# A change to a kernel

A Trainium2 kernel in raw Bass. Each change is traced through the code before it is run; then its result is given, and at the end why.

## The inputs

From the reference program:

~~~python
kernel_name = 'mk_xattn_seq_d4_seqx_r4_a7ee6d'
~~~

The reference program's inputs, by name, type and shape:

~~~text
x: float32 [16, 100, 256]
ctx_1024: float32 [16, 361, 256]
mask_BxS2_bf1: bool [16, 361]
L0_xattn_wq: float32 [256, 256]
L0_xattn_bq: float32 [256]
L0_xattn_wk: float32 [256, 256]
L0_xattn_bk: float32 [256]
L0_xattn_wv: float32 [256, 256]
L0_xattn_bv: float32 [256]
L0_xattn_wo: float32 [256, 256]
L0_xattn_bo: float32 [256]
L0_xattn_ln1_g: float32 [256]
L0_xattn_ln1_b: float32 [256]
L0_xattn_ln2_g: float32 [256]
L0_xattn_ln2_b: float32 [256]
L0_xattn_w1: float32 [256, 1024]
L0_xattn_b1: float32 [1024]
L0_xattn_w2: float32 [1024, 256]
L0_xattn_b2: float32 [256]
L1_xattn_wq: float32 [256, 1024]
L1_xattn_wk: float32 [256, 1024]
L1_xattn_wv: float32 [256, 1024]
L1_xattn_wo: float32 [1024, 256]
L1_xattn_norm_w: float32 [256]
L2_xattn_Wq: float32 [256, 1024]
L2_xattn_Wk: float32 [256, 1024]
L2_xattn_Wv: float32 [256, 1024]
L2_xattn_Wo: float32 [1024, 256]
L2_xattn_ln_gamma: float32 [256]
L2_xattn_ln_beta: float32 [256]
L3_xattn_Wq: float32 [256, 256]
L3_xattn_bq: float32 [256]
L3_xattn_Wk: float32 [256, 256]
L3_xattn_bk: float32 [256]
L3_xattn_Wv: float32 [256, 256]
L3_xattn_bv: float32 [256]
L3_xattn_Wo: float32 [256, 256]
L3_xattn_bo: float32 [256]
L3_xattn_gq: float32 [256]
L3_xattn_betaq: float32 [256]
L3_xattn_gkv: float32 [256]
L3_xattn_betakv: float32 [256]
~~~

## The kernel

This version passes the check below. Parts that the changes do not touch are left out, as marked.

~~~python
import concourse.bass as bass
from concourse import mybir
from contextlib import ExitStack
fp32 = mybir.dt.float32
f32r = mybir.dt.float32r
u8 = mybir.dt.uint8
ALU = mybir.AluOpType
ACT = mybir.ActivationFunctionType
AX = mybir.AxisListType
B, SQ, SK, E, H = 16, 100, 361, 256, 16
KE = E // 128
KV_TILES = -(-SK // 128)
KV_ROWS = [min(128, SK - 128 * t) for t in range(KV_TILES)]
SKP = 128 * KV_TILES
SKE = SK + SK % 2
# ... lines 16 to 27 left out
def build(nc, a, consts, out):
    stack = ExitStack()
    with stack:
# ... lines 31 to 114 left out
        NZ = {k: sem("narrow_" + k) for k in
             ("made", "scored", "maxed", "exped", "turned", "unloaded_even", "unloaded_odd",
# ... lines 117 to 128 left out
        def narrow_layer(nm):
# ... lines 130 to 158 left out
            def jobs_at(s, q):
                a_, b_ = [], []
                even = s % 2 == 0
                if q == 0:
                    if s >= 2:
                        a_.append(("O", s - 2, 0))
# ... lines 165 to 170 left out
                elif q == 1 and s <= B:
                    if s == 0:
                        a_.append(("B", 0, 0))
                    else:
                        a_.append(("P1", s - 1, 0))
# ... lines 176 to 178 left out
                elif q == 2 and s <= B:
                    if s:
                        a_.append(("N", s - 1, 0))
                    if s + 1 < B:
                        a_.append(("V", s + 1, 0))
# ... lines 184 to 189 left out
                elif q == 3 and s <= B:
                    if s:
                        a_.append(("M", s - 1, 0))
                    if s + 1 < B:
                        a_.append(("V", s + 1, 1))
# ... lines 195 to 200 left out
                return a_, b_
            SLOTS = [(s, q) for s in range(B + 1) for q in range(NSLOT)] + [(B + 1, 0)]
            ctx0, ctx1 = [[("C", n, k) for k in range(KE)] if first else [] for n in range(2)]
            FIRST = ([("W", 0, 0)] + ctx0 + [("W", 0, 1), ("K", 0, 0), ("K", 0, 1), ("X", 0, 0)] + [("Q", 0, t) for t in range(4)]
# ... lines 205 to 207 left out
            order = FIRST + [k for sl in SLOTS for part in jobs_at(*sl) for k in part if k[0] != "P1"]
            job_no = {k: n for n, k in enumerate(order)}
            assert len(job_no) == len(order)
            def taken(key):
                kind, s, n = key
                return {"K": lambda: (Z["k_low"], 2 * s + n + 1), "V": lambda: (Z["v_taken"], 2 * s + n + 1),
                        "C": lambda: (Z["c_low"], KE * s + n + 1), "X": lambda: (Z["x_low"], s // 2 + 1),
                        "Q": lambda: (Z["q_low"], 2 * s + n + 1), "P": lambda: (Z["po_taken"], s + 1),
                        "N": lambda: (Z["scaled"], s + 1), "M": lambda: (Z["o_taken"], s + 1), "O": lambda: (Z["added"], s + 1),
                        "B": lambda: (Z["bo_made"], 1), "W": lambda: (Z["biased"], n + 1)}[kind]()
            def bank(key):
                return PJ[job_no[key] % 2]
            with nc.Block() as block:
                @block.sync
                def _(sp):
# ... lines 223 to 264 left out
                    if first:
# ... lines 266 to 268 left out
                        sp.wait_ge(Z["made"], job_no["W", 0, 1] + 1)
                        load_weights(sp, "ffn")
                    for s in range(B):
                        if not first and s + 2 < B:
                            sp.wait_ge(Z["made"], job_no["V", s, 1] + 1)
# ... lines 274 to 293 left out
                def _(pe):
                    def begin(key):
                        n = job_no[key]
                        if n >= 2:
                            pe.wait_ge(*taken(order[n - 2]))
                        return PJ[n % 2]
                    def product3(dst, pairs):
# ... lines 301 to 303 left out
                        last.then_inc(Z["made"], 1)
# ... lines 305 to 309 left out
                    def biases(key):
# ... lines 311 to 325 left out
                        last.then_inc(Z["made"], 1)
                    def context_turn(key):
# ... lines 328 to 332 left out
                        last.then_inc(Z["made"], 1)
# ... lines 334 to 339 left out
                    def values(key):
# ... lines 341 to 351 left out
                        last.then_inc(Z["made"], 1)
                    def query_turn(key):
# ... lines 354 to 360 left out
                        last.then_inc(Z["made"], 1)
# ... lines 362 to 367 left out
                    def weigh(key, half):
# ... lines 369 to 373 left out
                        dst = begin(key) if half == 0 else bank(key)
# ... lines 375 to 380 left out
                        if half:
                            last.then_inc(Z["made"], 1)
                    def normal_turn(key):
# ... lines 384 to 388 left out
                        last.then_inc(Z["made"], 1)
                    def output_turn(key):
# ... lines 391 to 395 left out
                        last.then_inc(Z["made"], 1)
                    def project(key):
# ... lines 398 to 402 left out
                        last.then_inc(Z["made"], 1)
                    def output_bias(key):
# ... lines 405 to 409 left out
                        last.then_inc(Z["made"], 1)
                    def job(key):
                        {"W": biases, "C": context_turn, "K": keys, "V": values, "X": query_turn, "Q": queries, "P1": lambda k: weigh(("P",) + k[1:], 0), "P": lambda k: weigh(k, 1), "N": normal_turn,
                         "M": output_turn, "O": project, "B": output_bias}[key[0]](key)
# ... lines 414 to 440 left out
                    for key in FIRST:
                        job(key)
                    for s, q in SLOTS:
                        a_, b_ = jobs_at(s, q)
# ... lines 445 to 449 left out
                        for key in a_:
                            job(key)
                        if 1 <= g <= NSLOT * B:
                            turn(g - 1, 1)
                        for key in b_:
                            job(key)
                @block.scalar
                def _(act):
# ... lines 458 to 476 left out
                    def evict(key, dst, src, done, **kw):
                        act.wait_ge(Z["made"], job_no[key] + 1)
                        nc.scalar.activation(dst, src, ACT.Identity if "bias" in kw else ACT.Copy, **kw).then_inc(Z[done], 1)
                    def keys(key):
# ... lines 481 to 485 left out
                        evict(key, KS[:, s % 2, 0, t, :], bank(key)[:, 0:SKE], "k_high", bias=BIAS[:, t:t + 1], scale=1.0)
                    def values(key):
                        _, s, n = key
                        if n == 0:
                            evict(key, VN[:, s % 2, 0:2, :, 0:16], bank(key)[:, 0:2 * E].rearrange("p (t h d) -> p t h d", t=2, h=H), "v_taken")
                        else:
                            evict(key, VN[0:KV_ROWS[2], s % 2, 2, :, 0:16], bank(key)[0:KV_ROWS[2], 0:E].rearrange("p (h d) -> p h d", h=H), "v_taken")
                    def context(key):
# ... lines 494 to 496 left out
                        evict(key, CTH2[:, s % 2, k, 0:SK], bank(key)[:, 0:SK], "c_high")
                    def queries(key):
# ... lines 499 to 501 left out
                        evict(key, QA[:, s // 2 % 2, t, :], bank(key)[:, 0:2 * SQ], "q_high", bias=BIAS[:, 4 + t:5 + t], scale=1.0)
                    def job(key):
                        kind, s, n = key
                        if kind == "K":
                            keys(key)
                        elif kind == "V":
                            values(key)
                        elif kind == "C":
                            context(key)
                        elif kind == "X":
                            evict(key, XTH[:, :, :].rearrange("p k n -> p (k n)"), bank(key)[:, 0:4 * SQ], "x_high")
                        elif kind == "Q":
                            queries(key)
                        elif kind == "P":
                            evict(key, PC[:, :], bank(key)[:, 0:4 * SQ], "po_taken")
                        elif kind == "M":
                            evict(key, OT[:, 0:KE, :].rearrange("p k n -> p (k n)"), bank(key)[:, 0:KE * SQ], "o_taken")
# ... lines 519 to 522 left out
                            act.wait_ge(Z["turned"], 2 * (g - 2) + j // 2 + 1)
                        nc.scalar.activation(P[:, (4 * g + j) % 8, 0:SK], PSB[0:SQ, j, 0:SK], ACT.Exp, bias=MX[:, s % 2, 4 * q + j:4 * q + j + 1],
                                             scale=1.0).then_inc(Z["exped"], 1)
                    def unload(g):
                        act.wait_ge(Z["turned"], 2 * g + 1)
                        if g >= QUADS:
                            act.wait_ge(Z["made"], job_no["P", (g - QUADS) // NSLOT, 0] + 1)
                        nc.scalar.activation(pt(g)[:, 0:2 * KV_TILES * SQ].rearrange("p (n c) -> p n c", n=2), PPB[:, :, 0:KV_TILES * SQ],
                                             ACT.Copy).then_inc(Z["unloaded_even"], 1)
                    split_high(0)
                    double(0)
                    for key in FIRST[:lead - 3]:
                        job(key)
                    split_high(2)
                    for key in FIRST[lead - 3:lead]:
                        job(key)
                    split_high(1)
                    for key in FIRST[lead:]:
                        job(key)
                    for s, q in SLOTS:
                        a_, b_ = jobs_at(s, q)
                        g = NSLOT * s + q
# ... lines 545 to 555 stand in the diff
                        for key in b_:
                            job(key)
                @block.vector
                def _(dve):
                    def split_low(c):
                        dve.wait_ge(Z["w_high"], PARTS.index(c) + 1)
                        at, n = ((WK, E), (WV, E), (WQ, 512))[c]
                        for k in range(KE):
                            src = RAWD[:, k, :] if c == 2 else raw(c, E)[:, k, :]
                            last = nc.vector.scalar_tensor_tensor(out=w(WL, at, n, k, 0, n), in0=src, scalar=GQ[:, k:k + 1] if c == 2 else col(nm + "cg", k),
                                                                  in1=w(WH, at, n, k, 0, n).bitcast(fp32), op0=ALU.mult, op1=ALU.subtract)
                        last.then_inc(Z["w_low"], 1)
                    def double(k):
                        dve.wait_ge(w_in[nm][2], 16)
                        nc.vector.tensor_copy(RAWD[:, k, :].rearrange("p (h u d) -> p h u d", h=H, u=2),
                                              raw(2, E)[:, k, :].rearrange("p (h d) -> p h d", h=H).unsqueeze(2).to_broadcast([128, H, 2, 16])
                                              ).then_inc(Z["doubled_odd"], 1)
                    def biases(key):
                        m = key[2]
                        dve.wait_ge(Z["made"], job_no[key] + 1)
                        at = VEC_COLS[nm + "bk"] + 4 * m
                        part = BIAS[:, 4 * m:4 * m + 4]
                        nc.vector.tensor_tensor(part, bank(key)[:, 4 * m:4 * m + 4], VEC[:, at:at + 4], ALU.add).then_inc(Z["biased"], 1)
# ... lines 579 to 590 left out
                    def normal(key):
                        s = key[1]
                        src = bank(key)[0:SQ, 0:512].rearrange("p (h r) -> p h r", h=H)
                        dve.wait_ge(Z["made"], job_no[key] + 1)
                        nc.vector.reciprocal(RDEN[:, :], src[:, :, 16]).then_inc(Z["inverse"], 1)
                        dve.wait_ge(Z["inverse"], s + 1)
                        if s:
                            dve.wait_ge(Z["made"], job_no["M", s - 1, 0] + 1)
                        nc.vector.tensor_tensor(ON[:, :].rearrange("p (h d) -> p h d", h=H), src[:, :, 0:16], RDEN[:, :].unsqueeze(2).to_broadcast([SQ, H, 16]),
                                                ALU.mult).then_inc(Z["scaled"], 1)
                    def finish(key):
                        s = key[1]
                        x = X[:, s, :]
                        dve.wait_ge(Z["made"], job_no[key] + 1)
                        dve.wait_ge(Z["out_biased"], s + 1)
                        nc.vector.tensor_tensor(x, bank(key)[0:SQ, 0:E], x, ALU.add).then_inc(Z["added"], 1)
                    def job(key):
                        kind, s, n = key
                        if kind == "K":
                            if s >= 2:
                                dve.wait_ge(strips_out[s % 2], 128 * (s // 2 - 1) + 64 * (n + 1))
                            biased_low(key, KS[:, s % 2, 1, n, :], KS[:, s % 2, 0, n, :], bank(key)[:, 0:SKE], BIAS[:, n:n + 1], "k_high", 2 * s + n + 1, "k_low")
                        elif kind == "Q":
                            biased_low(key, QB[:, s // 2 % 2, n, :], QA[:, s // 2 % 2, n, :], bank(key)[:, 0:2 * SQ], BIAS[:, 4 + n:5 + n], "q_high",
                                       2 * s + n + 1, "q_low")
                        elif kind == "C":
                            if s >= 2:
                                dve.wait_ge(kept_out[s % 2], 32 * (s // 2))
                            plain_low(key, CTL2[:, s % 2, n, 0:SK], CTH2[:, s % 2, n, 0:SK], bank(key)[:, 0:SK], "c_high", KE * s + n + 1, "c_low")
                        elif kind == "X":
                            plain_low(key, XTL[:, :, :].rearrange("p k n -> p (k n)"), XTH[:, :, :].rearrange("p k n -> p (k n)"), bank(key)[:, 0:4 * SQ],
                                      "x_high", s // 2 + 1, "x_low")
                        elif kind == "N":
                            normal(key)
                        elif kind == "O":
                            finish(key)
                        elif kind == "B":
                            dve.wait_ge(Z["made"], job_no[key] + 1)
                            if first:
                                dve.wait_ge(s_rows, 16 * len(row_src))
                            nc.vector.tensor_tensor(BO[:, :], bank(key)[0:SQ, 0:E], ROWS[:, 0 if first else 3, :], ALU.add).then_inc(Z["bo_made"], 1)
                        elif kind == "W":
                            biases(key)
# ... lines 634 to 638 left out
                    def unload(g):
                        dve.wait_ge(Z["turned"], 2 * g + 2)
                        if g >= QUADS:
                            dve.wait_ge(Z["made"], job_no["P", (g - QUADS) // NSLOT, 0] + 1)
# ... lines 643 to 668 left out
                    def x_norm(u):
                        dve.wait_ge(Z["x_rstd"], u // 2 + 1)
                        if u:
                            dve.wait_ge(Z["made"], job_no["X", u - 2, 0] + 1)
# ... lines 673 to 690 left out
                    for key in FIRST[:lead - 3]:
                        job(key)
                    x_norm(0)
                    dve.wait_ge(Z["gain"], 1)
                    split_low(2)
                    for key in FIRST[lead - 3:lead]:
                        job(key)
                    split_low(1)
                    x_stats(2)
                    x_moments(2)
                    for key in FIRST[lead:lead + 4]:
                        job(key)
                    if first:
                        for t in range(KV_TILES):
                            context_stats(2, t)
                        context_moments(2)
                    for key in FIRST[lead + 4:]:
                        job(key)
                    x_norm(2)
                    for s, q in SLOTS:
                        a_, b_ = jobs_at(s, q)
                        g = NSLOT * s + q
                        turns = 1 <= g <= NSLOT * B
                        if s < B:
# ... lines 715 to 726 stand in the diff
                                context_stats(s + 3, q)
                            else:
                                context_moments(s + 3)
                        if s % 2 and s + 3 < B:
                            if q == 1:
                                x_stats(s + 3)
                            elif q == 2:
                                x_moments(s + 3)
                            elif q == 3:
                                x_norm(s + 3)
                @block.gpsimd
                def _(pool):
                    def context_norm(s):
                        pool.wait_ge(Z["c_moments"], s + 1)
                        nc.gpsimd.tensor_scalar(EV[:, 0:KV_TILES], MV[:, 0:KV_TILES, 1], 1e-5, None, ALU.add).then_inc(Z["c_power"], 1)
                        pool.wait_ge(Z["c_power"], s + 1)
                        nc.gpsimd.tensor_tensor(RS[:, 0:KV_TILES], EV[:, 0:KV_TILES], HALF[:, 0:KV_TILES], ALU.pow).then_inc(Z["c_rstd"], 1)
                        pool.wait_ge(Z["c_rstd"], s + 1)
                        if s >= 2:
                            pool.wait_ge(Z["made"], job_no["C", s - 2, KE - 1] + 1)
                        for t, r in enumerate(KV_ROWS):
                            last = nc.gpsimd.tensor_scalar(CN[0:r, s % 2, t, :], CS[s % 2][0:r, t, :], MV[0:r, t, 0:1], RS[0:r, t:t + 1], ALU.subtract, ALU.mult)
# ... lines 749 to 777 left out
        def feed_forward():
            G = 4
            GS = G * SQ
# ... lines 781 to 792 left out
            T32 = local("T32", [128, KE, GS])
# ... lines 794 to 805 left out
            with nc.Block() as block:
# ... lines 807 to 873 left out
                def _(act):
# ... lines 875 to 877 left out
                    def gain(i, k):
# ... lines 879 to 881 left out
                        nc.scalar.activation(T32[:, k, :], turns[k][:, 0:GS], ACT.Identity, bias=col("b2n", k), scale=col("g2", k)).then_inc(Z["gained"], 1)
# ... lines 883 to 912 left out
                def _(dve):
# ... lines 914 to 933 left out
                    def split(i, k):
# ... lines 935 to 937 left out
                        nc.vector.tensor_copy(YH[:, i % 2, k, :], T32[:, k, :]).then_inc(Z["y_high"], 1)
                        dve.wait_ge(Z["y_high"], KE * i + k + 1)
                        nc.vector.tensor_tensor(YL[:, i % 2, k, :], T32[:, k, :], YH[:, i % 2, k, :].bitcast(fp32), ALU.subtract).then_inc(Z["y_low"], 1)
# ... lines 941 to 983 left out
        def wide_layers():
            NS, HP = 2 * B, H // 2
            NB, NT = 4, 3
# ... lines 987 to 989 left out
            Z = {k: sem("wide_" + k) for k in
                 ("made", "scored", "maxed", "exped", "turned", "unloaded_even", "unloaded_odd", "weighed",
# ... lines 992 to 995 left out
                  "copied", "shuffled", "rotated", "joined", "m_float", "m_tables", "w_high", "w_low", "padded")}
# ... lines 997 to 1008 left out
            T32 = local("T32", [128, NT, SKE])
            SH, AC = local("SH", [128, NB, SKE]), local("AC", [128, NB, SKE])
# ... lines 1011 to 1021 left out
            def rope(s):
                return s >= B
            def jobs_at(s, p):
                after_scores, after_turn = [], []
                if s + 1 < NS:
                    after_scores.append(("K", s + 1, p))
                if s % 2 and s + 1 < NS:
                    after_turn.append(("Q", s + 1, p))
                if s % 2 == 0 and p == 7 and s + 2 < NS:
# ... lines 1031 to 1035 left out
                if p == 5 and s < NS:
                    after_turn.append(("R", s, 0))
                if p in (2, 3, 4) and s < NS:
                    after_turn.append(("V", s, 3 + p - 2))
                if p in (6, 7) and s + 1 < NS:
                    after_turn.append(("V", s + 1, p - 6))
                if p == 0 and 0 < s < NS:
                    after_turn.append(("V", s, 2))
                return after_scores, after_turn
            SLOTS = [(s, p) for s in range(NS) for p in range(HP)] + [(NS, p) for p in range(6)]
            FIRST = [("X", 0, 0)] + [("K", 0, p) for p in range(HP)] + [("Q", 0, p) for p in range(HP)] + [("V", 0, c) for c in range(3)]
            job_no = {k: n for n, k in enumerate(FIRST + [k for sl in SLOTS for part in jobs_at(*sl) for k in part])}
            order = list(job_no)
            turn_no = {k: n for n, k in enumerate(k for k in job_no if k[0] in "KQ" and rope(k[1]))}
# ... lines 1050 to 1055 left out
            def turns_of(g):
                if not 0 <= g < HP * NS:
                    return []
                after_scores, after_turn = jobs_at(*divmod(g, HP))
                return [key for key in after_scores + after_turn if key in turn_no]
# ... lines 1061 to 1070 left out
            def bank(key):
                return BANKS[job_no[key] % 3]
            def taken(key):
                kind, s, n = key
                if kind in "KQ" and rope(s):
                    return Z["copied"], turn_no[key] + 1
# ... lines 1077 to 1083 left out
            with nc.Block() as block:
                @block.sync
                def _(sp):
# ... lines 1087 to 1093 left out
                    mask(B)
                    mask(B + 1)
                    sp.wait_ge(Z["w_low"], 5)
                    load_weights(sp, "L2")
                    for s in range(NS):
                        if s + 1 < NS:
                            sp.wait_ge(Z["c_low"], KE * (s + 1))
                            context(s + 1)
                        if rope(s) and s + 2 < NS:
                            sp.wait_ge(Z["m_tables"], s - B + 1)
                            mask(s + 2)
                        if s == B:
                            sp.wait_ge(Z["w_low"], len(CHUNKS))
                            load_weights(sp, "L3")
                        if s == B + 1:
                            sp.wait_ge(Z["added"], B)
                            sp.dma_start(WO[:, :].rearrange("p (t n) -> p t n", t=8),
                                         a["L2_xattn_Wo"].rearrange("(t p) n -> p t n", p=128)).then_inc(wo2_in, 16)
                @block.tensor
                def _(pe):
                    def begin(key):
# ... lines 1115 to 1120 stand in the diff
                        for n, (l, r) in enumerate(todo):
                            last = nc.tensor.matmul(dst, l, r, start=n == 0, stop=n == len(todo) - 1)
                        last.then_inc(Z["made"], 1)
                    def keys(key):
                        _, s, p = key
                        c = s % 3
                        pe.wait_ge(Z["c_low"], KE * (s + 1))
                        pe.wait_ge(Z["w_low"], chunks_needed(key))
                        product3(begin(key)[:, 0:SKE], [(w(WH, "K", k, 128 * p, 128 * p + 128), w(WL, "K", k, 128 * p, 128 * p + 128),
                                                         CTH2[:, c, k, :], CTL2[:, c, k, :]) for k in range(KE)])
                    def values(key):
                        _, s, n = key
                        part, t = divmod(n, KV_TILES)
                        r, c = KV_ROWS[t], s % 3
                        pe.wait_ge(Z["w_low"], chunks_needed(key))
                        product3(begin(key)[0:r, 0:512], [(CTH2[:, c, k, 128 * t:128 * t + r], CTL2[:, c, k, 128 * t:128 * t + r],
                                                           w(WH, "V", k, 512 * part, 512 * part + 512),
                                                           w(WL, "V", k, 512 * part, 512 * part + 512)) for k in range(KE)])
                    def query_turn(key):
                        s = key[1]
                        if rope(s):
# ... lines 1142 to 1145 left out
                        for k in range(KE):
                            for v in range(2):
                                src = X[:, s - B + v, :] if rope(s) else XN[:, v, :]
                                last = nc.tensor.transpose(dst[:, 2 * SQ * k + SQ * v:2 * SQ * k + SQ * v + SQ], src[:, 128 * k:128 * k + 128],
                                                           ident[0:SQ, 0:SQ])
                        last.then_inc(Z["made"], 1)
# ... lines 1152 to 1157 left out
                    def spread(key):
# ... lines 1159 to 1164 left out
                        last.then_inc(Z["made"], 1)
                    def project(key):
# ... lines 1167 to 1175 left out
                        last.then_inc(Z["made"], 1)
                    def job(key):
                        {"K": keys, "V": values, "X": query_turn, "Q": queries, "R": spread, "O": project}[key[0]](key)
                    def scores(s, p):
# ... lines 1180 to 1184 left out
                        if rope(s):
# ... lines 1186 to 1188 left out
                        if rope(s):
                            for n, r in halves:
                                nc.tensor.matmul(PS_[n][0:SQ, 0:SKE], FILL[r, :], MNEG[r, v, :], start=True, stop=False)
                        for m, (Q_, K_) in enumerate(((QH, KH), (QH, KL), (QL, KH))):
                            for n, r in halves:
                                last = nc.tensor.matmul(PS_[n][0:SQ, 0:SKE], Q_[r, p, q], K_[r, p, :], start=m == 0 and not rope(s), stop=m == 2)
# ... lines 1195 to 1219 left out
                    for key in FIRST:
                        job(key)
                    for s, p in SLOTS:
                        after_scores, after_turn = jobs_at(s, p)
                        g = HP * s + p
                        if s < NS:
                            scores(s, p)
                        for key in after_scores:
                            job(key)
                        if 1 <= g <= HP * NS:
                            turn(g - 1)
                        for key in after_turn:
                            job(key)
                        if g % 2 and 3 <= g <= HP * NS + 1:
                            weigh(g - 3)
                            weigh(g - 2)
                @block.scalar
                def _(act):
                    def split_high(c):
                        l, m, _, _ = CHUNKS[c]
                        act.wait_ge(w_in["L1" if l == 0 else "L2"]["KVQ".index(m)], 16)
                        if c in CHUNK_AFTER:
                            act.wait_ge(Z["made"], job_no[CHUNK_AFTER[c]] + 1)
                        if l == 0 and m == "Q":
                            for k in range(KE):
                                last = nc.scalar.activation(chunk_of(WH, c)[:, k], raw_chunk(c)[:, k], ACT.Identity, bias=0.0, scale=col("nw", k))
                        else:
                            last = nc.scalar.activation(chunk_of(WH, c), raw_chunk(c), ACT.Copy, scale=0.125 if m == "Q" else 1.0)
                        last.then_inc(Z["w_high"], 1)
                    def context_high(s, k):
                        if k == 0:
                            act.wait_ge(ctx_in, 16 * (s + 1))
                            if s >= 3:
                                act.wait_ge(Z["made"], job_no["V", s - 3, 5] + 1)
                        nc.scalar.activation(CTH2[:, s % 3, k, 0:SK], ctx_raw(s)[:, k, :], ACT.Copy).then_inc(Z["c_high"], 1)
                    def plain_high(key, hi, n, done):
                        act.wait_ge(Z["made"], job_no[key] + 1)
                        nc.scalar.activation(hi, bank(key)[:, 0:n], ACT.Copy).then_inc(Z[done], 1)
                    def copy_turn(key):
                        n, r = (SKE if key[0] == "K" else 2 * SQ), turn_no[key]
                        act.wait_ge(Z["made"], job_no[key] + 1)
                        if r >= NT:
                            act.wait_ge(Z["rotated"], r - NT + 1)
                        nc.scalar.activation(T32[:, r % NT, 0:n], bank(key)[:, 0:n], ACT.Copy).then_inc(Z["copied"], 1)
                    def rotated_high(key):
                        kind, s, p = key
                        r = turn_no[key]
                        act.wait_ge(Z["joined"], r + 1)
                        hi, n, done = (KH, SKE, "k_high") if kind == "K" else (QH, 2 * SQ, "q_high")
                        nc.scalar.activation(hi[:, p, :], AC[:, r % NB, 0:n], ACT.Copy).then_inc(Z[done], 1)
                    def key_or_query(key, before):
                        kind, s, p = key
                        if not rope(s):
                            plain_high(key, (KH if kind == "K" else QH)[:, p, :], SKE if kind == "K" else 2 * SQ, "k_high" if kind == "K" else "q_high")
                            return
                        copy_turn(key)
                    def values(key):
                        _, s, n = key
                        part, t = divmod(n, KV_TILES)
                        r = KV_ROWS[t]
                        act.wait_ge(Z["made"], job_no[key] + 1)
                        if s:
                            act.wait_ge(Z["weighed"], HP * (s - 1) + 4 * part + 4)
                        nc.scalar.activation(V[0:r, 1024 * t + 512 * part:1024 * t + 512 * part + 512], bank(key)[0:r, 0:512],
                                             ACT.Copy).then_inc(Z["v_taken"], 1)
                    def spread(key):
                        _, s, r = key
                        act.wait_ge(Z["made"], job_no[key] + 1)
                        nc.scalar.activation(OT[:, 4 * r:4 * r + 4, :].rearrange("p t q -> p (t q)"), bank(key)[:, 0:4 * SQ],
                                             ACT.Copy).then_inc(Z["spread"], 1)
                    def job(key):
                        kind = key[0]
                        if kind in "KQ":
                            key_or_query(key, None)
                        elif kind == "V":
                            values(key)
                        elif kind == "X":
                            plain_high(key, XTH[:, :, :].rearrange("p k n -> p (k n)"), 4 * SQ, "x_high")
                        elif kind == "R":
                            spread(key)
# ... lines 1300 to 1312 left out
                    turns = list(turn_no)
# ... lines 1314 to 1317 left out
                    job(("X", 0, 0))
                    split_high(2)
                    for p in range(HP):
                        job(("K", 0, p))
                    split_high(3)
                    split_high(4)
                    for key in FIRST[1 + HP:]:
                        job(key)
                    for k in range(KE):
                        context_high(1, k)
                    for s, p in SLOTS:
                        after_scores, after_turn = jobs_at(s, p)
                        g = HP * s + p
                        if s < NS:
                            exponential(g, 0)
                        for key in after_scores:
                            job(key)
                        if s < NS:
# ... lines 1336 to 1338 left out
                        if 1 <= g <= HP * NS:
                            unload(g - 1)
                        for key in after_turn:
                            job(key)
                        if p in (2, 3) and s + 2 < NS:
# ... lines 1344 to 1347 left out
                def _(dve):
                    def split_low(c):
                        l, m, _, _ = CHUNKS[c]
                        dve.wait_ge(Z["w_high"], c + 1)
                        hi, lo, src = chunk_of(WH, c), chunk_of(WL, c), raw_chunk(c)
                        if l == 0 and m == "Q":
                            for k in range(KE):
                                last = nc.vector.scalar_tensor_tensor(out=lo[:, k], in0=src[:, k], scalar=col("nw", k), in1=hi[:, k].bitcast(fp32),
                                                                      op0=ALU.mult, op1=ALU.subtract)
                        elif m == "Q":
                            for k in range(KE):
                                last = nc.vector.scalar_tensor_tensor(out=lo[:, k], in0=src[:, k], scalar=0.125, in1=hi[:, k].bitcast(fp32),
                                                                      op0=ALU.mult, op1=ALU.subtract)
                        else:
                            last = nc.vector.tensor_tensor(lo, src, hi.bitcast(fp32), ALU.subtract)
                        last.then_inc(Z["w_low"], 1)
                    def context_low(s, k):
                        dve.wait_ge(Z["c_high"], KE * s + k + 1)
                        nc.vector.tensor_tensor(CTL2[:, s % 3, k, 0:SK], ctx_raw(s)[:, k, :], CTH2[:, s % 3, k, 0:SK].bitcast(fp32),
                                                ALU.subtract).then_inc(Z["c_low"], 1)
                    def plain_low(key, lo, hi, n, high, n_high, low):
                        dve.wait_ge(Z[high], n_high)
# ... lines 1370 to 1377 stand in the diff
                        nc.vector.tensor_tensor(AC[:, r % NB, 0:n], AC[:, r % NB, 0:n], SH[:, r % NB, 0:n], ALU.add).then_inc(Z["joined"], 1)
                    def rotated_low(key):
                        kind, s, p = key
                        r = turn_no[key]
                        if kind == "K":
                            dve.wait_ge(Z["k_high"], HP * s + p + 1)
                            nc.vector.tensor_tensor(KL[:, p, :], AC[:, r % NB, 0:SKE], KH[:, p, :].bitcast(fp32), ALU.subtract).then_inc(Z["k_low"], 1)
                        else:
                            dve.wait_ge(Z["q_high"], HP * (s // 2) + p + 1)
                            nc.vector.tensor_tensor(QL[:, p, :], AC[:, r % NB, 0:2 * SQ], QH[:, p, :].bitcast(fp32), ALU.subtract).then_inc(Z["q_low"], 1)
                    def key_or_query(key):
                        kind, s, p = key
                        if rope(s):
                            shuffle(key)
                        elif kind == "K":
                            plain_low(key, KL[:, p, :], KH[:, p, :], SKE, "k_high", HP * s + p + 1, "k_low")
                        else:
                            plain_low(key, QL[:, p, :], QH[:, p, :], 2 * SQ, "q_high", HP * (s // 2) + p + 1, "q_low")
                    def query_turn(key):
                        s = key[1]
                        plain_low(key, XTL[:, :, :].rearrange("p k n -> p (k n)"), XTH[:, :, :].rearrange("p k n -> p (k n)"), 4 * SQ,
                                  "x_high", s // 2 + 1, "x_low")
                    def job(key):
                        if key[0] in "KQ":
                            key_or_query(key)
                        elif key[0] == "X":
                            query_turn(key)
                        elif key[0] == "O":
                            finish(key)
# ... lines 1407 to 1415 left out
                    def invert(s, r):
# ... lines 1417 to 1420 left out
                        if n:
                            dve.wait_ge(Z["made"], job_no["R", (n - 1) // 2, (n - 1) % 2] + 1)
# ... lines 1423 to 1429 left out
                    def finish(key):
                        s = key[1]
                        x = X[:, s % B, :]
                        dve.wait_ge(Z["made"], job_no[key] + 1)
                        nc.vector.tensor_tensor(x, bank(key)[0:SQ, 0:E], x, ALU.add).then_inc(Z["added"], 1)
# ... lines 1435 to 1456 left out
                    def x_norm(s):
                        dve.wait_ge(Z["x_rstd"], s // 2 + 1)
                        if s:
                            dve.wait_ge(Z["made"], job_no["X", s - 2, 0] + 1)
# ... lines 1461 to 1463 left out
                    turns = list(turn_no)
# ... lines 1465 to 1467 left out
                    nc.vector.memset(P[:, :, SK:SKP], 0.0)
                    nc.vector.tensor_copy(FILL[:, :], CON[:, C_FILL:C_FILL + SQ]).then_inc(Z["padded"], 1)
                    for v in range(2):
                        x_stats(0, v)
                    x_moments(0)
                    split_low(0)
                    for k in range(KE):
                        context_low(0, k)
                    x_norm(0)
                    split_low(1)
                    job(("X", 0, 0))
                    split_low(2)
                    for p in range(HP):
                        job(("K", 0, p))
                    split_low(3)
                    split_low(4)
                    for key in FIRST[1 + HP:1 + 2 * HP]:
                        job(key)
                    for k in range(KE):
                        context_low(1, k)
                    for s, p in SLOTS:
                        after_scores, after_turn = jobs_at(s, p)
                        g = HP * s + p
                        if s < NS:
                            maximum(g)
                        if p == 2 and s:
                            scale(s - 1, 1)
                        if p == 6 and s < NS:
                            scale(s, 0)
                        for key in turns_of(g - 1):
                            join(key)
                        if p == 0 and s:
                            invert(s - 1, 1)
                        if p == 4 and s < NS:
                            invert(s, 0)
                        for key in after_scores:
                            job(key)
                        if 1 <= g <= HP * NS:
                            unload(g - 1)
                        for key in after_turn:
                            job(key)
                        for key in turns_of(g - 1):
                            rotated_low(key)
                        if s > B:
                            if p == 6 and s < NS:
                                post_stats(s - 1)
                            if p == 7 and s < NS:
                                post(s - 1)
                        if s % 2 == 0 and s + 2 < B:
                            if p in (2, 3):
                                x_stats(s + 2, p - 2)
                            if p == 4:
                                x_moments(s + 2)
                            if p == 6:
                                x_norm(s + 2)
                        if p in (2, 3) and s + 2 < NS:
                            context_low(s + 2, p - 2)
                        for c in CHUNKS_AT.get((s, p), ()):
                            split_low(c)
                    post_stats(NS - 1)
                    post(NS - 1)
                @block.gpsimd
                def _(pool):
# ... lines 1531 to 1540 left out
                        nc.gpsimd.tensor_tensor(RS[:, 4:6], EV[:, 4:6], HALF[:, 4:6], ALU.pow).then_inc(Z["x_rstd"], 1)
                    def post_rstd(s):
                        m = s - B + 1
                        pool.wait_ge(Z["p_moments"], m)
                        nc.gpsimd.tensor_scalar(EV[:, 3:4], MV[:, 3:4, 1], 1e-3, None, ALU.add).then_inc(Z["p_power"], 1)
                        pool.wait_ge(Z["p_power"], m)
                        nc.gpsimd.tensor_tensor(RS[:, 3:4], EV[:, 3:4], HALF[:, 3:4], ALU.pow).then_inc(Z["p_rstd"], 1)
                    def tables(s):
                        m, slot = s - B + 1, s % 2
                        pool.wait_ge(mask_in[slot], 16 * ((s - B) // 2 + 1))
                        nc.gpsimd.tensor_copy(MF[:, :], M8[:, slot, :]).then_inc(Z["m_float"], 1)
                        pool.wait_ge(Z["m_float"], m)
                        nc.gpsimd.tensor_tensor(COSM[:, :], cos, MF[:, :], ALU.mult)
                        nc.gpsimd.tensor_tensor(SINM[:, :], sin, MF[:, :], ALU.mult)
                        if s - B >= 2:
                            pool.wait_ge(Z["scored"], HP * (s - 1))
                        nc.gpsimd.tensor_scalar(MNEG[:, slot, :], MF[:, :], -1.0, None, ALU.add).then_inc(Z["m_tables"], 1)
                        pool.wait_ge(Z["m_tables"], m)
                    def rotate(key):
                        r = turn_no[key]
                        slot, n = r % NB, SKE if key[0] == "K" else 2 * SQ
                        src, ac, sh, c, t = T32[:, r % NT, 0:n], AC[:, slot, 0:n], SH[:, slot, 0:n], COSM[:, :], SINM[:, :]
# ... lines 1563 to 1568 stand in the diff
                            n2 = HP * k2[1] + k2[2] + 1 if k2[0] == "K" else HP * (k2[1] // 2) + k2[2] + 1
                            pool.wait_ge(Z["k_low" if k2[0] == "K" else "q_low"], n2)
                        nc.gpsimd.tensor_tensor(ac, src, c, ALU.mult)
                        nc.gpsimd.tensor_tensor(sh, sh, t, ALU.mult).then_inc(Z["rotated"], 1)
                    turns = list(turn_no)
                    x_rstd(0)
                    for s, p in SLOTS:
                        after_scores, after_turn = jobs_at(s, p)
                        if p == 0 and s + 1 < NS and rope(s + 1):
                            tables(s + 1)
                        for key in after_scores + after_turn:
                            if key in turn_no:
                                rotate(key)
                        if s % 2 == 0 and s + 2 < B and p == 4:
                            x_rstd(s + 2)
                        if B < s < NS and p == 6:
                            post_rstd(s - 1)
                    post_rstd(NS - 1)
            here.close()
        for what in PHASES:
            if what == "ffn":
                feed_forward()
            elif what == "wide":
# ... lines 1592 to 1650 left out
~~~

## The check

Each version is built for the chip and then run in the instruction-level simulator with its race detector on. The run must end, and the outputs must be finite and agree with the reference within bounds. A version can fail by a data race, a semaphore race, a deadlock, NaN or inf, wrong values, a read of memory that it has not written, or a refusal by the build. The simulator fills memory that was never written with NaN and refuses most reads of bytes that still belong to an earlier tile. The race detector takes semaphore waits and drains, with what follows from them, as order. Queue order serves between TensorE's matmuls and transposes, except in the row-tile case below; on another engine it does not order a compute instruction's write after an earlier compute instruction's read, whatever the distance. It also counts as data races, when nothing orders them, two engines on one PSUM bank and 32-partition quadrant, reads included; two matmuls from different row tiles of one tiling mode into one bank and quadrant; and two Pool instructions in which different Q7 cores both read or both write the same 16 partitions, the cores being counted from each operand's start partition. A wait on an engine's compute instruction covers its earlier compute instructions. Most reads of SBUF or PSUM bytes last written under another tensor's name are refused, padding included.

## Change 1, to the kernel above

~~~diff
--- before.py
+++ after.py
@@ -545,11 +545,15 @@
                         turns = 1 <= g <= NSLOT * B
                         if turns:
                             unload(g - 1)
+                        for key in a_:
+                            if key[0] == "M":
+                                job(key)
                         if s < B:
                             exponential(g, 0)
                             exponential(g, 1)
                         for key in a_:
-                            job(key)
+                            if key[0] != "M":
+                                job(key)
                         if s < B:
                             exponential(g, 2)
                             exponential(g, 3)
@@ -715,12 +719,12 @@
                             maximum(g, 0)
                             maximum(g, 1)
                         for key in a_:
-                            if key[0] == "N":
+                            if key[0] in "NO":
                                 job(key)
                         if turns:
                             unload(g - 1)
                         for key in a_ + b_:
-                            if key[0] != "N":
+                            if key[0] not in "NO":
                                 job(key)
                         if first and s + 3 < B:
                             if q < KV_TILES:
@@ -1115,6 +1119,8 @@
                         n = job_no[key]
                         if n >= 3:
                             pe.wait_ge(*taken(order[n - 3]))
+                            if order[n - 3] in turn_no:
+                                pe.wait_ge(Z["shuffled"], turn_no[order[n - 3]] + 1)
                         return BANKS[n % 3]
                     def product3(dst, pairs):
                         todo = [x for lh, ll, rh, rl in pairs for x in ((lh, rh), (lh, rl), (ll, rh))]
@@ -1370,8 +1376,8 @@
                         nc.vector.tensor_tensor(lo, bank(key)[:, 0:n], hi.bitcast(fp32), ALU.subtract).then_inc(Z[low], 1)
                     def shuffle(key):
                         n, r = (SKE if key[0] == "K" else 2 * SQ), turn_no[key]
-                        dve.wait_ge(Z["copied"], r + 1)
-                        nc.vector.stream_shuffle(SH[:, r % NB, 0:n], T32[:, r % NT, 0:n], [q ^ 1 for q in range(32)]).then_inc(Z["shuffled"], 1)
+                        dve.wait_ge(Z["made"], job_no[key] + 1)
+                        nc.vector.stream_shuffle(SH[:, r % NB, 0:n], bank(key)[:, 0:n], [q ^ 1 for q in range(32)]).then_inc(Z["shuffled"], 1)
                     def join(key):
                         n, r = (SKE if key[0] == "K" else 2 * SQ), turn_no[key]
                         dve.wait_ge(Z["rotated"], r + 1)
@@ -1563,6 +1569,7 @@
                         if key[0] == "Q":
                             src, ac, sh = [x.rearrange("p (v q) -> p v q", v=2) for x in (src, ac, sh)]
                             c, t = [x[:, 0:SQ].unsqueeze(1).to_broadcast([128, 2, SQ]) for x in (cos, sin)]
+                        pool.wait_ge(Z["copied"], r + 1)
                         pool.wait_ge(Z["shuffled"], r + 1)
                         if r >= NB:
                             k2 = turns[r - NB]
~~~

### Trace

1. The diff, hunk by hunk.
- Hunk 1 (narrow, ScalarE): "M" jobs of `a_` move ahead of `exponential(g, 0)` and `exponential(g, 1)`. Touches `OT`, bank `PJ`, `made`, `o_taken`, `exped`.
- Hunk 2 (narrow, VectorE): "O" jobs of `a_` move ahead of `unload(g - 1)`. Touches `X`, `PJ`, `made`, `out_biased`, `added`, `turned`.
- Hunk 3 (wide, TensorE `begin`): adds a wait on `shuffled` when job `n - 3` is in `turn_no`.
- Hunk 4 (wide, VectorE `shuffle`): source goes from `T32[:, r % NT]` to `bank(key)[:, 0:n]`; the wait goes from `copied >= r + 1` to `made >= job_no[key] + 1`.
- Hunk 5 (wide, GpSimd `rotate`): adds a wait `copied >= r + 1`.

2. Hunk 1, the moved "M" eviction. At `q == 3`, `s >= 1`, `a_` begins with `("M", s - 1, 0)`. TensorE runs the `a_` jobs before `turn(g - 1, 1)`. For `s = 1`, with four slots per `s`, `g = 7`. ScalarE now runs `unload(6)`, then `evict(("M", 0, 0))`, then `exponential(7, 0)`.
Can `made >= job_no["M", 0, 0] + 1` depend on `exped` of group 7? `begin` for M waits `taken(order[n - 2])`, a job of slot (1, 2), which ScalarE or VectorE handles in that earlier slot. The printed TensorE turn in this slot concerns `g - 1 = 6`, whose exponentials were issued in slot (1, 2). The TensorE lines before `a_` (445 to 449) are left out. On the printed lines no cycle forms. The last trip, `s = B = 16`, has no exponentials, so the order there is unchanged.

3. Hunk 1, waits lost by the move. `evict` writes `OT[:, 0:KE, :]` after only `made`. The earlier reader of `OT` is the TensorE job `("O", s - 2, 0)` at `q == 0` of the same `s`. It comes before M in `order`, and a wait on a TensorE instruction covers its earlier ones. So `act.wait_ge(Z["made"], job_no[key] + 1)` itself orders the overwrite, without help from the exponentials. Relative order among ScalarE jobs is kept, since M was first in `a_`.

4. Hunk 2, the moved `finish`. At `q == 0`, `s >= 2`, `a_` begins with `("O", s - 2, 0)`. For `s = 2`, `g = 8`: VectorE runs the maxima, then `finish(("O", 0, 0))`, then `unload(7)`, which waits `turned >= 16`. TensorE makes O in `a_`, before `turn(7, 1)`. Waiting for O first follows TensorE's own order.
`finish` carries its own waits, `made` and `out_biased >= s + 1`, and writes `X[:, 0, :]`, which the printed lines of `unload` do not name. The producer of `out_biased` is left out. The test `key[0] in "NO"` is a substring test: "P1" is not a substring, and only "N" and "O" match. Each job still runs exactly once, and `added` still rises in `s` order. No fault here on the printed lines.

5. Hunk 4, operand legality. `stream_shuffle` now reads `bank(key)`, the destination of `nc.tensor.matmul` in `product3`, so PSUM. The Trainium skill, page "VectorE: DVE Perf Modes", lists `STREAM_SHUFFLE` with a rate for PSUM operands. It is the only tensor input. The extent is `n = SKE = 362` for K, or `2 * SQ = 200` for Q, both within 512 columns. `keys` writes `begin(key)[:, 0:SKE]`, and `made` orders the read after it. The operand is legal and written.

6. Hunk 4, who else touches that bank. For a rope key (`s >= 16`), ScalarE runs `copy_turn`:
`act.wait_ge(Z["made"], job_no[key] + 1)`, then for `r >= NT` a wait on `rotated`, then `nc.scalar.activation(T32[:, r % NT, 0:n], bank(key)[:, 0:n], ACT.Copy)`.
VectorE now runs:
`dve.wait_ge(Z["made"], job_no[key] + 1)`, then `nc.vector.stream_shuffle(SH[...], bank(key)[:, 0:n], ...)`.
Both read the same bank, the same columns, all four quadrants. The removed line `dve.wait_ge(Z["copied"], r + 1)` was VectorE's wait on that ScalarE copy.

7. Does another wait order the two reads? First trip: `jobs_at(15, 0)` appends `("K", 16, 0)` to `after_scores`, and `rope(16)` holds, so `r = 0`, `g = 120`. `("Q", 16, 0)` follows in `after_turn` with `r = 1`.
- VectorE in slot (15, 0), before the job: `maximum(120)`, no `join` because `turns_of(119)` holds no rope key, then `invert(14, 1)`. The printed wait in `invert` is on `made` of an earlier R job. The bodies of `maximum` and part of `invert` are left out.
- ScalarE in the same slot: `exponential(120, 0)`, then `copy_turn`. With `r = 0 < 3` the only wait is `made`. ScalarE has no printed wait on `shuffled`.
- TensorE cannot relay the order. Job K(16, 0) precedes both reads. The waits on `copied` and `shuffled` for `r = 0` stand in `begin` of job `n + 3`, after both.
Nothing printed puts either read before the other.

8. Middle and last trips. For `r = 10`, ScalarE waits `rotated >= 8`, which follows `shuffled >= 8`, the shuffle of `r = 7`, not of `r = 10`. VectorE's `join` of the previous slot waits `rotated` for keys below `r`, which follows `copied` of those keys only. `rotated_low` waits `k_high` of earlier keys, and `k_high` for this key needs `joined >= r + 1`, which comes after the shuffle. The last key, `("K", 31, 7)` in slot (30, 7), has the same shape. The Trainium skill, page "PSUM — Partial Sum Buffer", states that a ScalarE read and a VectorE read of one bank and quadrant collide. The check counts such a pair as a data race. It stands unordered for every rope key.

9. Hunk 3, bank reuse. `BANKS[n % 3]` is rewritten by job `n + 3`. `taken` gives `copied >= turn_no + 1` for ScalarE's read, and the new wait `shuffled >= turn_no + 1` covers VectorE's. `shuffled` rises once per rope key in `turn_no` order, so the count is exact. A cycle? Before the shuffle of a key in `after_turn`, VectorE runs `unload(g - 1)`, and TensorE issues `turn(g - 1)` before the `after_turn` jobs. The shuffle of job `n` needs only work TensorE issued up to `n`. The write-after-read is closed, but the two readers stay unordered with each other.

10. Hunk 5 and the SBUF tiles. `rotate` reads `T32[:, r % NT]`, formerly covered through `shuffled`. The new `pool.wait_ge(Z["copied"], r + 1)` covers it directly. The overwrite of `T32` waits `rotated >= r - 2`. For `SH[:, r % 4]`: the shuffle of `r` follows `made` of its job, which follows `copied` of job `n - 3` when that is a rope key; `join` on VectorE, the last reader of the slot, waits `rotated`. The old chain through `copied >= r + 1` is shorter now, which leaves a second, possible race on `SH`.

11. Weighing. Hunks 1 and 2 show no cycle on the printed lines, and the PSUM source is a legal operand. The fault of steps 6 to 8 holds on every schedule: ScalarE's `copy_turn` and VectorE's `shuffle` both start from the same `made` value and read one PSUM bank with no wait between them. It is first met at `("K", 16, 0)`, ahead of any `SH` reuse at `r = 4`. The forecast is a data race by PSUM bank conflict.

Verdict before the run: it fails with a data race (chance of passing: 3 in 100).

### Result

The version failed with a data race.

~~~text
PsumBankConflict: PSUM bank conflict (core 0): Activation READ(PJ0) and the earlier DVE READ(PJ0) both use PSUM bank 0, partitions 0-31, and nothing orders them: the earlier instruction is DVE instruction #1259 and engine Activation is only synchronized with DVE instructions through #1256.
Prior Instruction I-28037 : DVE StreamShuffle wait:S[wide_made]>=337 out=[dt.float32@wide_SH_set:[[1448, 128], [1, 362]]] in=[dt.float32@PJ0_set:[[512, 128], [1, 362]]] mask=(1, 0, 3, 2, 5, 4, 7, 6, 9, 8, 11, 10, 13, 12, 15, 14, 17, 16, 19, 18, 21, 20, 23, 22, 25, 24, 27, 26, 29, 28, 31, 30)  update:S[wide_shuffled]++1
Current Instruction I-23973 : ACT Activation wait:S[wide_made]>=337 out=[dt.float32@wide_T32_set:[[1086, 128], [1, 362]]] in=[dt.float32@PJ0_set:[[512, 128], [1, 362]], 0, 1, 0] func=ActivationFunctionType.Copy  update:S[wide_copied]++1
~~~

## Trying a fix

Steps 6 to 8 found this: `PJ0` is `bank(key)`, both readers wait `wide_made` >= 337, and Activation is synchronized only through DVE #1256, short of StreamShuffle #1259. One read must wait for the other; restoring the `copied` wait in `shuffle` reuses an edge the passing kernel had.

~~~diff
--- before.py
+++ after.py
@@ -1377,5 +1377,5 @@
                     def shuffle(key):
                         n, r = (SKE if key[0] == "K" else 2 * SQ), turn_no[key]
-                        dve.wait_ge(Z["made"], job_no[key] + 1)
+                        dve.wait_ge(Z["copied"], r + 1)
                         nc.vector.stream_shuffle(SH[:, r % NB, 0:n], bank(key)[:, 0:n], [q ^ 1 for q in range(32)]).then_inc(Z["shuffled"], 1)
                     def join(key):
~~~

`copied` >= `r + 1` puts ScalarE's read, and the matmuls before it, ahead of the shuffle, which still reads PSUM. `begin` waits for `shuffled` before rewriting the bank. No wait is added that could close a cycle, and `SH` regains its old order. What remains is a fault in the narrow hunks, or a left-out line that takes a bank without `begin`; both look unlikely. Chance of passing: 90 in 100.

The patched version passed the check.

The run confirms that `copied` closes the bank conflict; it was not run on a chip. The patch cures the fault and keeps the PSUM source and both narrow reorderings, though no run tested any hunk alone. It gives up starting `shuffle` at `made`: ScalarE's copy is again ahead of it. `shuffled` now implies `copied`, so `pool.wait_ge(Z["copied"], r + 1)` in `rotate` is redundant. The `shuffled` wait in `begin` is still needed.

## Why change 1 failed

The rule is in the check and in the Trainium skill, "PSUM — Partial Sum Buffer": two engines may not use one bank and quadrant together, reads included. In the kernel before the change `copy_turn` was the bank's one printed reader for a rope key; `shuffle` read `T32`, after `copied`.

A chip would be harmed where the two reads overlap (not run): that page reports `PSUM_COLLISION`, status 1004, and wrong data for colliding readers.

The trace in hindsight. Step 6 decided it, by setting `copy_turn` and `shuffle` side by side on one `made` value; step 7 found no other wait. One conclusion is false, the possible race on `SH` in step 10.

Steps 2, 3, 4, 5 and 7 rested partly on left-out lines: TensorE's slot lines, the reader of `OT`, the producer of `out_biased`, `queries`, `maximum`. The message confirms step 7 for the reported pair. Step 8's "every rope key" is not run beyond it.

Step 10's possible race on `SH` is ruled out by printed lines that the step overlooked. A slot holds at most two rope keys, so before the shuffle of `r` VectorE has already run `rotated_low` for key `r - 4`. Its wait on `k_high` or `q_high` follows `rotated_high`, which waits until that key's `join`, the last reader of the slot, is done. The runs do not test this: the failing one stopped at the bank conflict, and the patched version orders `SH` through `copied` as well. The patched version keeps both narrow reorderings and the PSUM source, which settles steps 2 to 5 for the check.

To carry over. When a change moves an engine's read from an SBUF copy to the PSUM bank itself, list every other engine that reads or writes that bank in the same 32-partition quadrants, and find the waits that order each of those accesses against the new read. Two waits on the same producer count order each reader after the matmul, not the readers with each other.
